# A change to a kernel

A Trainium2 kernel in raw Bass. Each change is traced through the code before it is run; then its result is given, and at the end why.

## The kernel

This version passes the check below. Parts that the changes do not touch are left out, as marked.

~~~python
from contextlib import ExitStack
import concourse.bass as bass
from concourse import mybir
F32 = mybir.dt.float32
BF16 = mybir.dt.bfloat16
F16 = mybir.dt.float16
I32 = mybir.dt.int32
ALU = mybir.AluOpType
ACT = mybir.ActivationFunctionType
AX = mybir.AxisListType.X
AXY = mybir.AxisListType.XY
P = 128
CK = 121
KC = 6
TWO_PI = 6.283185307179586
TWO_PI_HI = 6.28125
TWO_PI_LO = TWO_PI - TWO_PI_HI
ROUND = 1.5 * 2.0 ** 23
PI_BELOW = 3.1415925
W_SCALE = 64.0
# ... lines 21 to 28 stand in the diff
def weave(a, w, every, lead=0):
    for _ in range(lead):
        next(w, None)
    for _ in a:
        for _ in range(every):
            next(w, None)
    for _ in w:
        pass
def build_kernel(nc, x, ctx_in, Wq, bq, Wk, bk, Wv, bv, Wo, bo, theta, phi, theta_noise, phi_noise, out):
    B, L, D = x.shape
    N = 722
    H = 16
    DH = D // H
    DC = D // P
    G = H // DC
    HH = H // 2
    NH = 2 * B
    NP = CK * KC
    HALF = N // 2
    SCALE = float(DH) ** -0.5
    NCAND = 8 * PIECES
    cuts = [N * i // PIECES for i in range(PIECES + 1)]
    assert D == DC * P and tuple(ctx_in.shape[2:]) == (KC, DC, CK)
    PHASES = range(-1, NH + 2)
    two, one, k_use = {}, {}, {}
    for i in PHASES:
# ... lines 55 to 57 left out
        if odd:
            if b < 0:
                use(one, ("xT", 0))
            if b + 1 < B:
                for half in range(2):
                    for m in range(2):
                        use(one, ("k", b + 1, m, half))
                        use(k_use, (b + 1, m, half))
                if b >= 0:
                    use(one, ("xT", b + 1))
# ... lines 68 to 70 left out
            if 0 <= b - 1 < B:
                use(one, ("x2T", b - 1))
                use(one, ("ffn", b - 1, 0))
                use(one, ("ffn", b - 1, 1))
        else:
            if b < B:
                for m in (2, 3):
                    for half in range(2):
                        use(one, ("k", b, m, half))
                        use(k_use, (b, m, half))
# ... lines 81 to 87 left out
        if 0 <= i - 1 < NH:
            use(two, ("tau", i - 1))
# ... lines 90 to 92 left out
        for h in range(G, HH):
# ... lines 94 to 96 left out
    with es:
        def sb(name, shape, dt=F32):
            return es.enter_context(nc.sbuf_tensor(name, shape, dt))
        def sem(name):
            return es.enter_context(nc.semaphore(name))
        wq, wo = sb("wq", [P, DC, D]), sb("wo", [P, DC, D])
        wk2, wv2 = sb("wk2", [P, 2, DC, D], F16), sb("wv2", [P, 2, DC, D], F16)
        wcos, wsin = sb("wcos", [P, DC, D]), sb("wsin", [P, DC, D])
        ctx_f = sb("ctx_f", [P, 3, DC, CK])
        ctx2 = sb("ctx2", [P, 2, DC, NP], F16)
        k_f = sb("k_f", [P, 2, HALF])
        ks = sb("ks", [P, 2, 2, N], F16)
        kst = sb("kst", [P, 3, HH, NP], F16)
        qn = sb("qn", [L, H, 3 * DH], F16)
        qst = sb("qst", [P, 2, H, L], F16)
        tt = sb("tt", [L, HH, 3], F16)
        t_rest = sb("t_rest", [L, 2, HH])
        v = sb("v", [P, 3, KC, D // 2])
# ... lines 115 to 121 stand in the diff
        bk_c, bv_c = sb("bk_c", [P, DC]), sb("bv_c", [P, DC])
        bq2 = sb("bq2", [1, 2, D], F16)
        one16 = sb("one16", [1, L], F16)
        bo_b = sb("bo_b", [L, D])
        xq, xr, x1, att = (sb(n, [L, D]) for n in ("xq", "xr", "x1", "att"))
        sq = sb("sq", [L, 2, D])
        q_f, x2n = sq[:, 0, :], sq[:, 1, :]
# ... lines 129 to 137 stand in the diff
        again_m = sb("again_m", [P, 1])
        again_i = sb("again_i", [P, 1], I32)
        count, inv_count, new_sum, delta = (sb(n, [L, 1]) for n in ("count", "inv_count", "new_sum", "delta"))
# ... lines 141 to 146 stand in the diff
        wv_f = s_flat[:, HH * N:HH * N + DC * D].rearrange("p (c n) -> p c n", c=DC)
        v_flat = v[:, :, :, :].rearrange("p a k n -> p (a k n)")
        noise_c = v_flat[:, 0:DC * D].rearrange("p (c n) -> p c n", c=DC)
        ctx_first = s_flat[:, DC * D:DC * D + 3 * DC * CK].rearrange("p (k c n) -> p k c n", k=3, c=DC)
        noise_s = s_flat[:, HH * N + DC * D:HH * N + 2 * DC * D].rearrange("p (c n) -> p c n", c=DC)
        bq_r = att[0:1, :]
        turns = pT[:, :, :, :].rearrange("p a c n -> p (a c n)")[:, 0:DC * D].rearrange("p (c n) -> p c n", c=DC)
        ring2 = es.enter_context(nc.psum_tensor("ring2", [P, 2, 2, 512], F32))
        ring1 = es.enter_context(nc.psum_tensor("ring1", [P, 3, 512], F32))
        mix_bank = es.enter_context(nc.psum_tensor("mix_bank", [P, 512], F32))
        mix_ps, flag_ps = mix_bank[:, 0:L], mix_bank[0:1, P:P + HH]
        in_xq, in_xr, in_bias, in_bo = (sem(n) for n in ("in_xq", "in_xr", "in_bias", "in_bo"))
        in_ctx = [sem(f"in_ctx{n}") for n in range(3)]
        in_first = [sem(f"in_first{n}") for n in range(3)]
        kst_in = [sem(f"kst_in{n}") for n in range(2)]
        in_wk, in_wq, in_wv, in_wo = (sem(n) for n in ("in_wk", "in_wq", "in_wv", "in_wo"))
        in_angle = [sem("in_theta"), sem("in_phi")]
        stored = sem("stored")
        pool_const, dve_const, bq_ready, four_ready = (sem(n) for n in ("pool_const", "dve_const", "bq_ready", "four_ready"))
        split_ready, weight_step, angle_step, angle_ready, ffn_w = (
            sem(n) for n in ("split_ready", "weight_step", "angle_step", "angle_ready", "ffn_w"))
        two_full, two_read, one_full, one_read = (sem(n) for n in ("two_full", "two_read", "one_full", "one_read"))
# ... lines 169 to 176 stand in the diff
        res_ready, x1_ready, sqsum_ready, root_ready, y_ready = (
            sem(n) for n in ("res_ready", "x1_ready", "sqsum_ready", "root_ready", "y_ready"))
        def seen1(key):
            return one[key] + 1
        def seen2(key):
            return two[key] + 1
        def st_unit(i, g, c):
# ... lines 184 to 186 left out
        def _(sp):
            def weight(dst, src, done):
                sp.dma_start(dst, src.rearrange("(c p) n -> p c n", p=P)).then_inc(done, 16)
# ... lines 190 to 197 left out
            def load_xq(b):
                if b > 0:
                    sp.wait_ge(one_read, seen1(("xT", b - 1)))
# ... lines 201 to 205 left out
            def stack_k(b, m):
                half = 2 * b + m // 2
                n = DC * b + m
                if half >= 3:
                    sp.wait_ge(two_full, two["st", half - 3, 1, KC // 2 - 1] + 1)
                sp.wait_ge(one_read, seen1(("k", b, m, 1)))
                for j in range(G):
                    rows, head = slice(DH * j, DH * (j + 1)), G * (m % 2) + j
                    for at in (0, 2 * DH):
                        sp.dma_start(kst[at:at + DH, half % 3, head, 0:N], ks[rows, n % 2, 0, :]).then_inc(kst_in[n % 2], 16)
                sp.wait_ge(k_lo_ready, k_use[b, m, 1] + 1)
                for j in range(G):
                    rows, head = slice(DH * j, DH * (j + 1)), G * (m % 2) + j
                    sp.dma_start(kst[DH:2 * DH, half % 3, head, 0:N], ks[rows, n % 2, 1, :]).then_inc(kst_in[n % 2], 16)
# ... lines 220 to 226 left out
            for dst, src in ((bk_c, bk), (bv_c, bv)):
                sp.dma_start(dst[:, :], src.rearrange("(m p) -> p m", p=P),
# ... lines 229 to 238 left out
            sp.dma_start(bo_b[:, :], bo.rearrange("(a n) -> a n", a=1).broadcast_to([L, D])).then_inc(in_bo, 16)
# ... lines 240 to 269 left out
        def _(pool):
            pool.memset(ident[:, :], 0.0).then_inc(pool_const, 1)
            pool.wait_ge(pool_const, 1)
            pool.affine_select(out=ident[:, :], in_=ident[:, :], compare_op=ALU.not_equal, fill=1.0,
                               base=0, pattern=[[-1, P]], channel_multiplier=1).then_inc(pool_const, 1)
            pool.wait_ge(pool_const, 2)
            pool.tensor_scalar(ident16[:, :], ident[:, 0:L], 1.0, None, ALU.mult).then_inc(pool_const, 1)
            pool.wait_ge(pool_const, 3)
            pool.memset(ones[:, :], 1.0).then_inc(pool_const, 1)
# ... lines 279 to 281 left out
            pool.memset(kst[0:96, :, :, N:NP], 0.0).then_inc(pool_const, 1)
            pool.wait_ge(pool_const, 6)
            def fours(n):
                pool.memset(kst[96:99, n, :, :], T_SCALE).then_inc(four_ready, 1)
                pool.wait_ge(four_ready, n + 1)
            def low_ctx(b, kc):
# ... lines 288 to 290 left out
                pool.tensor_tensor(ctx2[:, 1, :, at], ctx_f[:, n % 3, :, :], ctx2[:, 0, :, at],
                                   ALU.subtract).then_inc(ctx_lo_ready, 1)
                pool.wait_ge(ctx_lo_ready, n + 1)
            def low_k(b, m, half):
                n, u = DC * b + m, k_use[b, m, half]
                at = slice(HALF * half, HALF * (half + 1))
                pool.wait_ge(one_read, seen1(("k", b, m, half)))
                pool.tensor_tensor(ks[:, n % 2, 1, at], k_f[:, u % 2, :], ks[:, n % 2, 0, at],
                                   ALU.subtract).then_inc(k_lo_ready, 1)
                pool.wait_ge(k_lo_ready, u + 1)
            def low_q(b):
                pool.wait_ge(one_read, seen1(("q", b)))
                pool.tensor_tensor(qn[:, :, 2 * DH:3 * DH], q_f.rearrange("p (h d) -> p h d", h=H),
                                   qn[:, :, 0:DH], ALU.subtract).then_inc(q_lo_ready, 1)
                pool.wait_ge(q_lo_ready, b + 1)
            def residual(b):
# ... lines 307 to 309 left out
                pool.tensor_tensor(xr[:, :], xr[:, :], bo_b[:, :], ALU.add).then_inc(res_ready, 1)
                pool.wait_ge(res_ready, b + 1)
            def attended_x(b):
# ... lines 313 to 315 left out
                pool.tensor_tensor(x1[:, :], att[:, :], xr[:, :], ALU.add).then_inc(x1_ready, 1)
                pool.wait_ge(x1_ready, b + 1)
            def sum_squares(b):
                pool.wait_ge(one_read, seen1(("ffn", b, 1)))
                pool.tensor_tensor(sq[:, 1, :], sq[:, 0, :], sq[:, 1, :], ALU.add).then_inc(sqsum_ready, 1)
                pool.wait_ge(sqsum_ready, b + 1)
            def y_of(b):
                pool.wait_ge(root_ready, b + 1)
                pool.tensor_tensor(att[:, :], x1[:, :], sq[:, 0, :], ALU.add).then_inc(y_ready, 1)
                pool.wait_ge(y_ready, b + 1)
            def split_tau(i):
                n = 5 * i
# ... lines 328 to 334 stand in the diff
                pool.tensor_tensor(t_rest[:, 1, :], t_rest[:, 0, :], tt[:, :, 0], ALU.subtract).then_inc(tau_step, 1)
                pool.wait_ge(tau_step, n + 3)
                pool.tensor_scalar(tt[:, :, 1], t_rest[:, 1, :], 1.0, None, ALU.mult).then_inc(tau_step, 1)
                pool.wait_ge(tau_step, n + 4)
                pool.tensor_tensor(tt[:, :, 2], t_rest[:, 1, :], tt[:, :, 1], ALU.subtract).then_inc(tau_step, 1)
                pool.wait_ge(tau_step, n + 5)
                pool.sem_inc(tau_split, 1)
            pool.wait_ge(in_bias, 48)
            pool.tensor_scalar(bq_r, bq_r, W_SCALE, None, ALU.mult).then_inc(bq_ready, 1)
            pool.wait_ge(bq_ready, 1)
            pool.tensor_scalar(bq2[:, 0, :], bq_r, 1.0, None, ALU.mult).then_inc(bq_ready, 1)
            pool.wait_ge(bq_ready, 2)
            pool.tensor_tensor(bq2[:, 1, :], bq_r, bq2[:, 0, :], ALU.subtract).then_inc(bq_ready, 1)
            pool.wait_ge(bq_ready, 3)
            for i in PHASES:
                b, odd = divmod(i, 2)
                attended = 0 <= i - 1 < NH
                if odd:
# ... lines 353 to 355 left out
                    if attended:
# ... lines 357 to 365 left out
                else:
# ... lines 367 to 369 left out
                    if attended:
# ... lines 371 to 386 left out
        def _(pe):
# ... lines 388 to 397 left out
            def three_terms(psum, lhs, w, done):
                for c in range(DC):
                    for n, (i, j) in enumerate(((0, 0), (0, 1), (1, 0))):
                        last = nc.tensor.matmul(psum, lhs(c, i), w(c, j), start=(c == 0 and n == 0),
                                                stop=(c == DC - 1 and n == 2))
                    if c == DC - 1:
                        last.then_inc(done, 1)
                    yield
            def k_of(b, m, half):
                if m == 0 and b == 0 and half == 0:
                    pe.wait_ge(split_ready, 1)
                pe.wait_ge(ctx_lo_ready, KC * b + KC // 2 * (half + 1))
                psum = slot1(("k", b, m, half))[:, 0:HALF]
                yield from three_terms(psum, lambda c, i: wk2[:, i, c, m * P:(m + 1) * P],
                                       lambda c, j: ctx2[:, j, c, half * HALF:(half + 1) * HALF], one_full)
            def v_of(b, kc):
# ... lines 414 to 416 left out
                yield from three_terms(psum, lambda c, i: ctx2[:, i, c, kc * CK:(kc + 1) * CK],
                                       lambda c, j: wv2[:, j, c, :], one_full)
            def transpose_x(key, src):
                psum = slot1(key)
                for c in range(DC):
                    last = nc.tensor.transpose(psum[:, c * L:(c + 1) * L], src[:, c * P:(c + 1) * P], ident[0:L, 0:L])
                last.then_inc(one_full, 1)
            def xT_of(b):
                pe.wait_ge(xn_ready, b + 1)
                transpose_x(("xT", b), xq)
                yield
            def q_of(b):
# ... lines 429 to 431 left out
                pe.wait_ge(one_read, seen1(("xT", b)))
                psum = slot1(("q", b))[0:L, :]
                for c in range(DC):
                    nc.tensor.matmul(psum, xT[:, c, :], wq[:, c, :], start=(c == 0), stop=False)
                    yield
                nc.tensor.matmul(psum, one16[:, :], bq2[:, 0, :], start=False, stop=False)
                nc.tensor.matmul(psum, one16[:, :], bq2[:, 1, :], start=False, stop=True).then_inc(one_full, 1)
                yield
            def o_of(b):
                if b == 0:
                    pe.wait_ge(in_wo, 16)
                pe.wait_ge(aT_ready, DC * (b + 1))
                psum = slot1(("o", b))[0:L, :]
                for c in range(DC):
                    last = nc.tensor.matmul(psum, aT[:, c, :], wo[:, c, :], start=(c == 0), stop=(c == DC - 1))
                    if c == DC - 1:
                        last.then_inc(one_full, 1)
                    yield
            def ffn_of(b):
                pe.wait_ge(x2n_ready, b + 1)
                transpose_x(("x2T", b), x2n)
                yield
                if b == 0:
                    pe.wait_ge(ffn_w, 2)
                pe.wait_ge(one_read, seen1(("x2T", b)))
                for n, w in enumerate((wcos, wsin)):
                    psum = slot1(("ffn", b, n))[0:L, :]
                    for c in range(DC):
                        last = nc.tensor.matmul(psum, x2T[:, c, :], w[:, c, :], start=(c == 0), stop=(c == DC - 1))
                        if c == DC - 1:
                            last.then_inc(one_full, 1)
# ... lines 463 to 469 stand in the diff
                    if h % G == 0:
                        n = DC * b + 2 * part + h // G
                        pe.wait_ge(kst_in[n % 2], 16 * 3 * G * (n // 2 + 1))
                    if h == 0:
                        pe.wait_ge(two_read, seen2(("qT", b, part)))
                    psum = slot2(("s", i, h))
                    for half in range(2):
                        last = nc.tensor.matmul(psum[0:L, half, 0:HALF], qst[0:3 * DH, b % 2, HH * part + h, :],
                                                kst[0:3 * DH, i % 3, h, half * HALF:(half + 1) * HALF],
                                                start=True, stop=True)
                    last.then_inc(two_full, 1)
                    yield
            def transpose_q(b):
                pe.wait_ge(q_lo_ready, b + 1)
                for part in range(2):
                    psum = slot2(("qT", b, part))
                    for h in range(HH):
                        last = nc.tensor.matmul(psum[0:3 * DH, h // G, (h % G) * L:(h % G + 1) * L],
                                                qn[:, HH * part + h, :], ident16[0:L, :], start=True, stop=True)
                    last.then_inc(two_full, 1)
                    yield
            def mix(i, g, c2):
                if c2 == 0:
                    pe.wait_ge(aT_ready, 2 * i + g)
# ... lines 494 to 496 left out
                for c in range(2):
                    kc = 2 * c2 + c
                    for j in range(G):
                        last = nc.tensor.matmul(mix_ps[DH * j:DH * (j + 1), :],
# ... lines 501 to 503 left out
                last.then_inc(mix_done, 1)
            def attend(i):
                b, part = divmod(i, 2)
                pe.wait_ge(tau_split, i + 1)
                pe.wait_ge(verified, i + 1)
                if i < 3:
                    pe.wait_ge(four_ready, i + 1)
                psum = slot2(("tau", i))
                for h in range(HH):
                    last = nc.tensor.matmul(psum[96:99, h // G, (h % G) * L:(h % G + 1) * L], tt[:, h, :],
                                            ident16[0:L, :], start=True, stop=True)
                last.then_inc(two_full, 1)
                yield
                pe.wait_ge(two_read, seen2(("tau", i)))
                before = None
                for g in range(2):
                    for c2 in range(KC // 2):
                        psum = slot2(("st", i, g, c2))
                        for c in range(2):
                            kc = 2 * c2 + c
                            for j in range(G):
                                last = nc.tensor.matmul(psum[0:CK, c, j * L:(j + 1) * L],
                                                        kst[0:99, i % 3, G * g + j, kc * CK:(kc + 1) * CK],
                                                        qst[0:99, b % 2, HH * part + G * g + j, :],
                                                        start=True, stop=True)
                        last.then_inc(two_full, 1)
                        yield
                        if before:
                            mix(*before)
                            yield
                        before = (i, g, c2)
                mix(*before)
                yield
            def chain(*parts):
                for part in parts:
                    yield from part
            def run(steps, n):
                for _ in range(n):
                    next(steps, None)
            pe.wait_ge(pool_const, 6)
            for i in PHASES:
                b, odd = divmod(i, 2)
                attended, scored = 0 <= i - 1 < NH, i + 1 < NH
                early = scores(i + 1, range(G)) if scored else iter(())
                late = scores(i + 1, range(G, HH)) if scored else iter(())
                units = attend(i - 1) if attended else iter(())
                if odd:
                    if b < 0:
                        run(xT_of(0), 1)
                    if b + 1 < B:
                        for half in range(2):
                            for m in range(2):
                                run(k_of(b + 1, m, half), 4)
                        if b >= 0:
                            run(xT_of(b + 1), 1)
                        run(q_of(b + 1), 5)
                    fill = ffn_of(b - 1) if 0 <= b - 1 < B else iter(())
                    run(fill, 5)
                    if b + 1 < B:
                        run(transpose_q(b + 1), 2)
                    run(early, 2)
                    if attended:
                        sum_flags(i - 1)
                    run(fill, 4)
                    run(early, 2)
                    run(units, 15)
                    run(late, 4)
                else:
                    if b < B:
                        for m in (2, 3):
                            for half in range(2):
                                run(k_of(b, m, half), 4)
                    fill = chain(*[v_of(b, kc) for kc in range(KC)]) if b < B else iter(())
                    run(fill, 12)
                    run(early, 2)
                    run(fill, 4)
                    if attended:
                        sum_flags(i - 1)
                    run(early, 2)
                    run(units, 15)
                    weave(late, fill, 2)
                    if b > 0:
                        run(o_of(b - 1), 4)
        @block.scalar
        def _(act):
            def full1(key):
                act.wait_ge(one_full, one[key] + 1)
                return ring1[:, one[key] % 3, :]
# ... lines 592 to 596 left out
            def k_of(b, m, half):
                n, u = DC * b + m, k_use[b, m, half]
                src = full1(("k", b, m, half))[:, 0:HALF]
                at = slice(HALF * half, HALF * (half + 1))
                if n >= 2 and half == 0:
                    act.wait_ge(kst_in[n % 2], 16 * 3 * G * (n // 2))
                nc.scalar.activation(ks[:, n % 2, 0, at], src, ACT.Identity, bias=bk_c[:, m:m + 1],
                                     scale=1.0 / W_SCALE)
                if u >= 2:
                    act.wait_ge(k_lo_ready, u - 1)
                nc.scalar.activation(k_f[:, u % 2, :], src, ACT.Identity, bias=bk_c[:, m:m + 1],
                                     scale=1.0 / W_SCALE).then_inc(one_read, 1)
# ... lines 609 to 629 left out
            def xT_of(b):
                copy(xT[:, :, :], full1(("xT", b))[:, 0:DC * L].rearrange("p (m l) -> p m l", m=DC))\
# ... lines 632 to 642 left out
            def qT_of(b):
                for part in range(2):
# ... lines 645 to 647 left out
                    dst = qst[0:3 * DH, b % 2, HH * part:HH * (part + 1), :]
# ... lines 649 to 654 left out
            def ln_sd(b, mv, sd, stat, done):
                act.wait_ge(stat, b + 1)
                nc.scalar.activation(sd[:, 0:1], mv[:, 1:2], ACT.Sqrt, bias=eps_t[:, :]).then_inc(done, 1)
            def x2T_of(b):
                copy(x2T[:, :, :], full1(("x2T", b))[:, 0:DC * L].rearrange("p (m l) -> p m l", m=DC))\
# ... lines 660 to 670 left out
            def score(i, h):
                src = full2(("s", i, h))
                if h == 0 and i == 1:
                    act.wait_ge(angle_step, 7)
                if h == 0 and i >= 2:
                    act.wait_ge(verified, i - 1)
                copy(S[0:L, HH * (i % 2) + h, :].rearrange("p (a n) -> p a n", a=2),
                     src[0:L, :, 0:HALF]).then_inc(two_read, 1)
            def mixed(i, g):
# ... lines 680 to 696 stand in the diff
                dst = qst[96:99, b % 2, HH * part:HH * (part + 1), :]
                copy(dst.rearrange("p (a j) l -> p a (j l)", a=2), src).then_inc(two_read, 1)
                if i == 0:
                    act.wait_ge(angle_ready, 2)
                for g in range(2):
                    for c2 in range(KC // 2):
# ... lines 703 to 706 left out
                        nc.scalar.activation(pT[0:CK, u % 3, :, :], src, ACT.Relu).then_inc(two_read, 1)
# ... lines 708 to 710 left out
            def run(steps, n):
                for _ in range(n):
                    next(steps, None)
            for dst, src, done in ((wk_f, Wk, in_wk), (wq[:, :, :], Wq, in_wq)):
                act.dma_start(dst, src.rearrange("(c p) n -> p c n", p=P)).then_inc(done, 16)
            act.wait_ge(dve_const, 1)
            ln_sd(0, mv1, sd1, ln1_stat, ln1_sd)
            for kc in range(KC):
                high_ctx(0, kc)
            act.wait_ge(in_bias, 48)
# ... lines 721 to 727 stand in the diff
                    if b + 1 < B:
                        k_of(b + 1, 0, 0)
# ... lines 730 to 750 stand in the diff
                        square(b - 1, 0)
                    if scored:
                        for h in range(G):
                            score(i + 1, h)
                            if h == 2 and 0 <= b - 1 < B:
                                square(b - 1, 1)
                    elif 0 <= b - 1 < B:
                        square(b - 1, 1)
                    if attended:
                        attend(i - 1)
                    if scored:
                        for h in range(G, HH):
                            score(i + 1, h)
                else:
                    if b < B:
                        k_of(b, 2, 0)
# ... lines 767 to 785 stand in the diff
                        ln_sd(b + 1, mv1, sd1, ln1_stat, ln1_sd)
                    if i == 2:
                        for n, w in enumerate((wcos, wsin)):
                            act.wait_ge(angle_ready, n + 1)
                            nc.scalar.activation(w[:, :, :], w[:, :, :], ACT.Sin).then_inc(ffn_w, 1)
                    for h in range(G):
# ... lines 792 to 795 left out
                    if attended:
                        attend(i - 1)
                    for h in range(G, HH):
# ... lines 799 to 806 left out
        def _(dve):
            done = [0]
            def after(n):
                dve.wait_ge(step, n)
            def counted(ins):
                ins.then_inc(step, 1)
                done[0] += 1
                return done[0]
            def stats(b, src, st, mv, stat):
                n = counted(nc.vector.bn_stats(st[:, :], src[:, :]))
                after(n)
                nc.vector.bn_aggr(mv[:, :], st[:, :]).then_inc(stat, 1)
            def normalise(b, src, mv, sd, dst, sd_done, ready):
                dve.wait_ge(sd_done, b + 1)
                n = counted(nc.vector.reciprocal(sd[:, 1:2], sd[:, 0:1]))
                after(n)
                nc.vector.tensor_scalar(dst, src[:, :], mv[:, 0:1], sd[:, 1:2],
                                        ALU.subtract, ALU.mult).then_inc(ready, 1)
            def ln1_stats(b):
                dve.wait_ge(in_xq, 16 * (b + 1))
                stats(b, xq, st1, mv1, ln1_stat)
            def ln1_apply(b):
                normalise(b, xq, mv1, sd1, xq[:, :], ln1_sd, xn_ready)
            def maxes(i, h):
                dve.wait_ge(two_read, seen2(("s", i, h)))
                for n in range(PIECES):
# ... lines 833 to 854 stand in the diff
                    after(n_mask)
                    n_fold = counted(nc.vector.tensor_tensor(fold[:, :, 2:2 + E // 2], over[:, :, 0:E // 2],
                                                             over[:, :, E // 2:E], ALU.add))
                    after(n_dif)
                    counted(nc.vector.reduce_sum(f_sum[:, :], dif[:, :, 0:E], AX))
                    after(n_fold)
                    n_count = counted(nc.vector.reduce_sum(n_over[:, :], fold[:, :, 0:2 + E // 2], AX))
                    after(n_count)
                    n = counted(nc.vector.reciprocal(step_t[:, :], n_over[:, :]))
                    after(n)
# ... lines 865 to 874 stand in the diff
                dve.wait_ge(fix, n + 1)
                nc.vector.reciprocal(inv_count[:, :], count[:, :]).then_inc(fix, 1)
                dve.wait_ge(fix, n + 2)
                nc.vector.scalar_tensor_tensor(delta[:, :], total, -1.0, inv_count[:, :],
                                               ALU.add, ALU.mult).then_inc(fix, 1)
# ... lines 880 to 894 stand in the diff
                nc.vector.transpose(againT[:, :], again[:, :]).then_inc(fix, 1)
                dve.wait_ge(fix, n + 2)
                nc.vector.reduce_max(again_m[:, :], againT[:, :], AX).then_inc(fix, 1)
                dve.wait_ge(fix, n + 3)
                nc.vector.tensor_copy(again_i[:, :], again_m[:, :]).then_inc(fix, 1)
                dve.wait_ge(fix, n + 4)
                left = [dve.value_load(again_i[32 * q:32 * q + 1, 0:1], min_val=0, max_val=1) for q in range(P // 32)]
                with dve.If(left[0] + left[1] + left[2] + left[3] > 0):
                    with dve.Fori(0, NEWTON_MAX) as _:
                        dve.sem_clear(fix)
# ... lines 905 to 911 stand in the diff
                nc.vector.tensor_tensor(t_rest[:, 1, :], t_rest[:, 0, :], tt[:, :, 0], ALU.subtract).then_inc(fix, 1)
                dve.wait_ge(fix, 3)
                nc.vector.tensor_scalar(tt[:, :, 1], t_rest[:, 1, :], 1.0, None, ALU.mult).then_inc(fix, 1)
                dve.wait_ge(fix, 4)
                nc.vector.tensor_tensor(tt[:, :, 2], t_rest[:, 1, :], tt[:, :, 1], ALU.subtract).then_inc(fix, 1)
                dve.wait_ge(fix, 5)
            def settle(i):
                dve.sem_clear(check_step)
                dve.wait_ge(flag_sum, i + 1)
                nc.vector.scalar_tensor_tensor(flag_bits[:, :], flag_ps, 0.0, bit[:, :], ALU.is_gt, ALU.mult,
                                               accum_out=flag_code[:, :]).then_inc(check_step, 1)
                dve.wait_ge(check_step, 1)
                nc.vector.tensor_copy(flag_i[:, :], flag_code[:, :]).then_inc(check_step, 1)
                dve.wait_ge(check_step, 2)
                todo = dve.value_load(flag_i[0:1, 0:1], min_val=0, max_val=2 ** HH - 1)
                with dve.If(todo > 0):
                    dve.wait_ge(tau_split, i + 1)
                    for h in range(HH):
                        with dve.If((todo >> h) & 1 > 0):
                            refine(i, h)
                    split_again(i)
                dve.sem_inc(verified, 1)
# ... lines 934 to 940 left out
            def angles(i, w, noise, shift):
# ... lines 942 to 947 left out
                link(nc.vector.scalar_tensor_tensor(w[:, :, :], w[:, :, :], shift, noise, ALU.add, ALU.add))
                yield
                link(nc.vector.tensor_scalar(turns, w[:, :, :], 1.0 / TWO_PI, ROUND, ALU.mult, ALU.add))
                link(nc.vector.tensor_scalar(turns, turns, ROUND, None, ALU.subtract))
                link(nc.vector.scalar_tensor_tensor(w[:, :, :], turns, -TWO_PI_HI, w[:, :, :], ALU.mult, ALU.add))
                link(nc.vector.scalar_tensor_tensor(w[:, :, :], turns, -TWO_PI_LO, w[:, :, :], ALU.mult, ALU.add))
                link(nc.vector.tensor_scalar(w[:, :, :], w[:, :, :], PI_BELOW, -PI_BELOW, ALU.min, ALU.max))
                dve.sem_inc(angle_ready, 1)
                yield
            def low_ctx(kc):
                at = slice(CK * kc, CK * (kc + 1))
                src = ctx_f[:, kc, :, :] if kc < 3 else ctx_first[:, kc - 3, :, :]
                dve.wait_ge(ctx_hi_ready, kc + 1)
                nc.vector.tensor_tensor(ctx2[:, 1, :, at], src, ctx2[:, 0, :, at], ALU.subtract).then_inc(ctx_lo_ready, 1)
            def split_weight(n, w2, w_f, loaded):
                dve.wait_ge(loaded, 16)
                nc.vector.tensor_scalar(w2[:, 0, :, :], w_f, W_SCALE, None, ALU.mult).then_inc(weight_step, 1)
                dve.wait_ge(weight_step, n + 1)
# ... lines 966 to 972 stand in the diff
                 counted(nc.vector.memset(fold[:, :, 0:2], TINY))][-1]
            after(n)
            ln1_stats(0)
            ln1_apply(0)
            split_weight(0, wk2, wk_f, in_wk)
            for kc in range(KC):
                low_ctx(kc)
            cosine, sine = angles(0, wcos, noise_c, TWO_PI / 4), angles(1, wsin, noise_s, 0.0)
            next(cosine)
            next(cosine)
            next(sine)
            split_weight(1, wv2, wv_f, in_wv)
            for i in range(NH):
# ... lines 986 to 998 stand in the diff
                    next(sine)
            settle(NH - 1)
            ln2_stats(B - 1)
            ln2_apply(B - 1)
_INS = ["x", "ctx_1024", "L0_xattn_Wq", "L0_xattn_bq", "L0_xattn_Wk", "L0_xattn_bk", "L0_xattn_Wv", "L0_xattn_bv",
        "L0_xattn_Wo", "L0_xattn_bo", "L0_ffn_theta", "L0_ffn_phi", "L0_ffn_theta_noise", "L0_ffn_phi_noise"]
def kernel(**inputs):
# ... lines 1006 to 1010 left out
    for name in _INS:
        a = np.asarray(inputs[name])
        if name == "ctx_1024":
            a = np.pad(a, ((0, 0), (0, CK * KC - a.shape[1]), (0, 0)))
            a = a.reshape(a.shape[0], KC, CK, -1, P).transpose(0, 4, 1, 3, 2)
# ... lines 1016 to 1022 left out
~~~

## The check

Each version is built for the chip and then run in the instruction-level simulator with its race detector on. The run must end, and the outputs must be finite and agree with the reference within bounds. A version can fail by a data race, a semaphore race, a deadlock, NaN or inf, wrong values, a read of memory that it has not written, or a refusal by the build. The simulator fills memory that was never written with NaN and refuses most reads of bytes that still belong to an earlier tile.

## Change 1, to the kernel above

~~~diff
--- before.py
+++ after.py
@@ -21,8 +21,8 @@
 T_SCALE = 4.0
 LN_EPS = 1e-5
 SUM_TOL = 1e-5
-PIECES = 12
-RANKS = (3, 5, 8, 8)
+PIECES = 16
+RANKS = (2, 4, 6, 8)
 NEWTON_MAX = 28
 TINY = 2.0 ** -20
 SCRATCH = 2048
@@ -115,7 +115,7 @@
         S = sb("S", [P, H, N])
         pT = sb("pT", [P, 3, 2, G * L])
         aT = sb("aT", [P, DC, L])
-        xT, x2T = sb("xT", [P, DC, L]), sb("x2T", [P, DC, L])
+        xT = x2T = sb("xT", [P, DC, L])
         ident = sb("ident", [P, P])
         ident16 = sb("ident16", [P, L], F16)
         ones = sb("ones", [L, 1])
@@ -129,9 +129,9 @@
         cand = sb("cand", [L, HH, NCAND])
         dif, over = sb("dif", [L, HH, NCAND]), sb("over", [L, HH, NCAND], BF16)
         fold = sb("fold", [L, HH, 2 + NCAND // 2], BF16)
-        neg_tau = sb("neg_tau", [L, 2, HH])
-        f_sum, step_t, n_over, row_sum, excess = (sb(n, [L, HH]) for n in ("f_sum", "step_t", "n_over", "row_sum", "excess"))
-        zero, above = sb("zero", [L, 1]), sb("above", [L, 1])
+        tau = sb("tau", [L, 2, HH])
+        f_sum, step_t, n_over, n_now, n_edge = (sb(n, [L, HH]) for n in ("f_sum", "step_t", "n_over", "n_now", "n_edge"))
+        zero, minus = sb("zero", [L, 1]), sb("minus", [L, 1])
         bit, flag_bits = sb("bit", [1, HH]), sb("flag_bits", [1, HH])
         flag_code, flag_i = sb("flag_code", [1, 1]), sb("flag_i", [1, 1], I32)
         again, againT = sb("again", [P, 32]), sb("againT", [P, 32])
@@ -141,6 +141,7 @@
         eps_t = sb("eps_t", [L, 1])
         st1, mv1, sd1 = sb("st1", [L, 6]), sb("mv1", [L, 2]), sb("sd1", [L, 2])
         st2, mv2, sd2 = sb("st2", [L, 6]), sb("mv2", [L, 2]), sb("sd2", [L, 2])
+        relu_row = dif[:, :, :].rearrange("p g n -> p (g n)")[:, 0:N]
         mask_row = over[:, :, :].rearrange("p g n -> p (g n)")[:, 0:N]
         s_flat = S[:, :, :].rearrange("p h n -> p (h n)")
         wk_f = s_flat[:, 0:DC * D].rearrange("p (c n) -> p c n", c=DC)
@@ -169,8 +170,8 @@
         ctx_hi_ready, ctx_lo_ready, k_lo_ready, q_lo_ready = (
             sem(n) for n in ("ctx_hi_ready", "ctx_lo_ready", "k_lo_ready", "q_lo_ready"))
         mix_done, aT_ready = sem("mix_done"), sem("aT_ready")
-        tau_ready, relu_done, flag_ready, flag_sum, verified, tau_step, tau_split = (
-            sem(n) for n in ("tau_ready", "relu_done", "flag_ready", "flag_sum", "verified", "tau_step", "tau_split"))
+        tau_ready, flag_ready, flag_sum, verified, tau_step, tau_split = (
+            sem(n) for n in ("tau_ready", "flag_ready", "flag_sum", "verified", "tau_step", "tau_split"))
         step, fix, check_step = sem("step"), sem("fix"), sem("check_step")
         ln1_stat, ln1_sd, xn_ready = sem("ln1_stat"), sem("ln1_sd"), sem("xn_ready")
         ln2_stat, ln2_sd, x2n_ready = sem("ln2_stat"), sem("ln2_sd"), sem("x2n_ready")
@@ -328,7 +329,7 @@
                 pool.wait_ge(tau_ready, i + 1)
                 if i > 0:
                     pool.wait_ge(two_full, two["tau", i - 1] + 1)
-                pool.tensor_scalar(t_rest[:, 0, :], neg_tau[:, i % 2, :], 1.0 / T_SCALE, None, ALU.mult).then_inc(tau_step, 1)
+                pool.tensor_scalar(t_rest[:, 0, :], tau[:, i % 2, :], -1.0 / T_SCALE, None, ALU.mult).then_inc(tau_step, 1)
                 pool.wait_ge(tau_step, n + 1)
                 pool.tensor_scalar(tt[:, :, 0], t_rest[:, 0, :], 1.0, None, ALU.mult).then_inc(tau_step, 1)
                 pool.wait_ge(tau_step, n + 2)
@@ -463,7 +464,9 @@
                         yield
             def sum_flags(i):
                 pe.wait_ge(flag_ready, i + 1)
-                nc.tensor.matmul(flag_ps, ones[:, :], excess[:, :], start=True, stop=True).then_inc(flag_sum, 1)
+                nc.tensor.matmul(flag_ps, ones[:, :], n_over[:, :], start=True, stop=False)
+                nc.tensor.matmul(flag_ps, minus[:, :], n_now[:, :], start=False, stop=False)
+                nc.tensor.matmul(flag_ps, ones[:, :], n_edge[:, :], start=False, stop=True).then_inc(flag_sum, 1)
             def scores(i, heads):
                 b, part = divmod(i, 2)
                 for h in heads:
@@ -680,17 +683,6 @@
                 act.wait_ge(mix_done, KC // 2 * (2 * i + g + 1))
                 m = 2 * (i % 2) + g
                 nc.scalar.activation(aT[:, m, :], mix_ps, ACT.Identity, bias=bv_c[:, m:m + 1]).then_inc(aT_ready, 1)
-            def check(i):
-                act.wait_ge(tau_ready, i + 1)
-                for h in range(HH):
-                    row = S[0:L, HH * (i % 2) + h, :]
-                    nc.scalar.activation(row, row, ACT.Relu, bias=neg_tau[:, i % 2, h:h + 1],
-                                         accum_out=row_sum[:, h:h + 1]).then_inc(relu_done, 1)
-                    if h == HH - 1:
-                        act.wait_ge(relu_done, HH * (i + 1))
-                        nc.scalar.activation(excess[:, :], row_sum[:, :], ACT.Relu,
-                                             bias=above[:, :]).then_inc(flag_ready, 1)
-                    yield
             def attend(i):
                 b, part = divmod(i, 2)
                 src = full2(("tau", i))[96:99, :, 0:G * L]
@@ -721,7 +713,6 @@
             for i in PHASES:
                 b, odd = divmod(i, 2)
                 attended, scored = 0 <= i - 1 < NH, i + 1 < NH
-                checks = check(i - 1) if attended else iter(())
                 if odd:
                     if b < 0:
                         xT_of(0)
@@ -730,21 +721,16 @@
                         k_of(b + 1, 1, 0)
                     if 0 <= b - 1 < B:
                         ln_sd(b - 1, mv2, sd2, ln2_stat, ln2_sd)
-                    run(checks, 2)
                     if b + 1 < B:
                         k_of(b + 1, 0, 1)
-                    run(checks, 1)
                     if b + 1 < B:
                         k_of(b + 1, 1, 1)
                         if b >= 0:
                             xT_of(b + 1)
-                    run(checks, 2)
                     if b + 1 < B:
                         q_of(b + 1)
-                    run(checks, 2)
                     if 0 <= b - 1 < B:
                         x2T_of(b - 1)
-                    run(checks, 1)
                     if b + 1 < B:
                         qT_of(b + 1)
                     if 0 <= b - 1 < B:
@@ -767,19 +753,14 @@
                         k_of(b, 2, 1)
                     if 0 <= b - 2 < B:
                         root(b - 2)
-                    run(checks, 2)
                     if b < B:
                         k_of(b, 3, 0)
-                    run(checks, 1)
                     if b < B:
                         k_of(b, 3, 1)
-                    run(checks, 1)
                     if b < B:
                         v_of(b, 0)
-                    run(checks, 2)
                     if b < B:
                         v_of(b, 1)
-                    run(checks, 2)
                     if b < B:
                         v_of(b, 2)
                     if b + 1 < B:
@@ -833,22 +814,20 @@
                     last = nc.vector.max(cand[:, h, 8 * n:8 * n + 8],
                                          S[0:L, HH * (i % 2) + h, cuts[n]:cuts[n + 1]])
                 return counted(last)
-            def thresholds(i, found, between):
-                t = neg_tau[:, i % 2, :]
+            def thresholds(i, found):
+                t = tau[:, i % 2, :]
                 t4 = t.rearrange("p (g a c) -> p g a c", a=1, c=1)
                 pieces = cand[:, :, :].rearrange("p g (n r) -> p g n r", r=8)
                 after(found)
                 n = counted(nc.vector.tensor_reduce(f_sum[:, :], pieces[:, :, :, 0:2], AXY, ALU.add))
                 after(n)
-                n = counted(nc.vector.tensor_scalar(t, f_sum[:, :], -1.0, -1.0 / (2 * PIECES), ALU.add, ALU.mult))
+                n = counted(nc.vector.tensor_scalar(t, f_sum[:, :], -1.0, 1.0 / (2 * PIECES), ALU.add, ALU.mult))
                 for turn, ranks in enumerate(RANKS):
-                    if turn == 1:
-                        between()
                     E = PIECES * ranks
                     after(n)
                     n = counted(nc.vector.tensor_tensor(
                         dif[:, :, 0:E].rearrange("p g (n r) -> p g n r", r=ranks), pieces[:, :, :, 0:ranks],
-                        t4.broadcast_to([L, HH, PIECES, ranks]), ALU.add))
+                        t4.broadcast_to([L, HH, PIECES, ranks]), ALU.subtract))
                     after(n)
                     n_mask = counted(nc.vector.tensor_scalar(over[:, :, 0:E], dif[:, :, 0:E], 0.0, None, ALU.is_ge))
                     n_dif = counted(nc.vector.tensor_scalar(dif[:, :, 0:E], dif[:, :, 0:E], 0.0, None, ALU.max))
@@ -865,10 +844,21 @@
                     n = counted(nc.vector.scalar_tensor_tensor(step_t[:, :], f_sum[:, :], -1.0, step_t[:, :],
                                                                ALU.add, ALU.mult))
                     after(n)
-                    last = nc.vector.tensor_tensor(t, t, step_t[:, :], ALU.subtract)
+                    last = nc.vector.tensor_tensor(t, t, step_t[:, :], ALU.add)
                     if turn < len(RANKS) - 1:
                         n = counted(last)
                 last.then_inc(tau_ready, 1)
+                dve.wait_ge(tau_ready, i + 1)
+                n = counted(nc.vector.tensor_tensor(
+                    over[:, :, :].rearrange("p g (n r) -> p g n r", r=8), pieces,
+                    t4.broadcast_to([L, HH, PIECES, 8]), ALU.is_ge))
+                after(n)
+                n_edge_at = counted(nc.vector.tensor_reduce(
+                    n_edge[:, :], over[:, :, :].rearrange("p g (n r) -> p g n r", r=8)[:, :, :, 7], AX, ALU.add))
+                n = counted(nc.vector.tensor_tensor(fold[:, :, 2:2 + NCAND // 2], over[:, :, 0:NCAND // 2],
+                                                    over[:, :, NCAND // 2:NCAND], ALU.add))
+                after(n)
+                nc.vector.reduce_sum(n_now[:, :], fold[:, :, :], AX).then_inc(flag_ready, 1)
             def newton(p, t, n, total):
                 nc.vector.tensor_scalar(mask_row, p, 0.0, None, ALU.is_gt, ALU.add,
                                         accum_out=count[:, :]).then_inc(fix, 1)
@@ -880,15 +870,18 @@
                 dve.wait_ge(fix, n + 3)
                 nc.vector.tensor_scalar(delta[:, :], delta[:, :], 0.0, None, ALU.max).then_inc(fix, 1)
                 dve.wait_ge(fix, n + 4)
-                nc.vector.tensor_tensor(t, t, delta[:, :], ALU.subtract).then_inc(fix, 1)
+                nc.vector.tensor_tensor(t, t, delta[:, :], ALU.add).then_inc(fix, 1)
                 nc.vector.scalar_tensor_tensor(p, p, delta[:, :], zero[:, :].broadcast_to([L, N]),
                                                ALU.subtract, ALU.max, accum_out=new_sum[:, :]).then_inc(fix, 1)
                 dve.wait_ge(fix, n + 6)
                 return n + 6
             def refine(i, h):
-                p, t = S[0:L, HH * (i % 2) + h, :], neg_tau[:, i % 2, h:h + 1]
+                p, t = relu_row, tau[:, i % 2, h:h + 1]
                 dve.sem_clear(fix)
-                n = newton(p, t, 0, row_sum[:, h:h + 1])
+                nc.vector.scalar_tensor_tensor(p, S[0:L, HH * (i % 2) + h, :], t, zero[:, :].broadcast_to([L, N]),
+                                               ALU.subtract, ALU.max, accum_out=new_sum[:, :]).then_inc(fix, 1)
+                dve.wait_ge(fix, 1)
+                n = newton(p, t, 1, new_sum[:, :])
                 n = newton(p, t, n, new_sum[:, :])
                 nc.vector.tensor_scalar(again[0:L, 0:1], new_sum[:, :], 1.0 + SUM_TOL, None, ALU.is_gt).then_inc(fix, 1)
                 dve.wait_ge(fix, n + 1)
@@ -905,7 +898,7 @@
                         newton(p, t, 0, new_sum[:, :])
             def split_again(i):
                 dve.sem_clear(fix)
-                nc.vector.tensor_scalar(t_rest[:, 0, :], neg_tau[:, i % 2, :], 1.0 / T_SCALE, None, ALU.mult).then_inc(fix, 1)
+                nc.vector.tensor_scalar(t_rest[:, 0, :], tau[:, i % 2, :], -1.0 / T_SCALE, None, ALU.mult).then_inc(fix, 1)
                 dve.wait_ge(fix, 1)
                 nc.vector.tensor_scalar(tt[:, :, 0], t_rest[:, 0, :], 1.0, None, ALU.mult).then_inc(fix, 1)
                 dve.wait_ge(fix, 2)
@@ -966,7 +959,7 @@
                 nc.vector.scalar_tensor_tensor(w2[:, 1, :, :], w_f, W_SCALE, w2[:, 0, :, :],
                                                ALU.mult, ALU.subtract).then_inc(split_ready, 1)
             nc.vector.memset(eps_t[:, :], LN_EPS).then_inc(dve_const, 1)
-            nc.vector.memset(above[:, :], -(1.0 + SUM_TOL)).then_inc(dve_const, 1)
+            nc.vector.memset(minus[:, :], -1.0).then_inc(dve_const, 1)
             for h in range(HH):
                 counted(nc.vector.memset(bit[:, h:h + 1], float(2 ** h)))
             n = [counted(nc.vector.memset(again[:, :], 0.0)), counted(nc.vector.memset(zero[:, :], 0.0)),
@@ -986,13 +979,15 @@
                 b, odd = divmod(i, 2)
                 for h in range(HH):
                     found = maxes(i, h)
+                    if h == 2 and i > 0:
+                        settle(i - 1)
                     if h == 1 and odd and b >= 1:
                         ln2_stats(b - 1)
                     if h == 4 and odd and b >= 1:
                         ln2_apply(b - 1)
                     if h == 4 and not odd and b + 1 < B:
                         ln1_stats(b + 1)
-                thresholds(i, found, lambda: settle(i - 1) if i > 0 else None)
+                thresholds(i, found)
                 if not odd and b + 1 < B:
                     ln1_apply(b + 1)
                 if i == 0:
~~~

### Trace

1. Hunks in diff order.
   - Constants: `PIECES` 12 to 16, `RANKS` to (2, 4, 6, 8); `NCAND` goes from 96 to 128.
   - `xT = x2T`: one SBUF buffer for two names.
   - `neg_tau` becomes `tau`; `row_sum`, `excess`, `above` give way to `n_now`, `n_edge`, `minus`.
   - `relu_row` is a view of `dif`.
   - Semaphore `relu_done` is gone.
   - `split_tau`: sign moved into the multiplier.
   - `sum_flags`: one matmul into `flag_ps` becomes three.
   - ACT `check` and its `run(checks, ...)` calls are removed; `flag_ready` moves to DVE.
   - `thresholds`: sign flips, no `between`, and a count appended at the end.
   - `newton`, `refine`, `split_again`: sign flips, and the relu is recomputed into `relu_row`.
   - Preamble: `minus` memset to -1.
   - Main DVE loop: `settle(i - 1)` moves from inside `thresholds(i)` to `h == 2`.

2. Sizes. `relu_row` needs 722 elements; `dif` has 8 * 128 = 1024. `mask_row` takes 722 of the 1024 in `over`. `cand` and `dif` each grow by 1024 bytes per partition, `over` by 512, `fold` by 256: 2816 in all, less 16*L bytes from the shared `xT`. `L` is not printed, so the total cannot be formed. The pieces are 45 or 46 wide, enough for `max` of 8.

3. Does the shared `xT` lose data? On ACT in an odd phase the order is `xT_of(b + 1)`, `q_of(b + 1)`, `x2T_of(b - 1)`. PE's last q matmul carries `.then_inc(one_full, 1)`. ACT's `q_of` body is left out, but its job is to read the q slot of `ring1` through `full1`. With that wait, the `x2T` write follows PE's last read of `xT`. The next `xT` write comes after both `square` calls, whose slots PE fills once it has read `x2T`. PE waits on `seen1(("x2T", b))` before the ffn matmuls. No fault shows here.

4. Flags: `n_over` is the count before the last step, `n_now` the count after it, `n_edge` the candidates of rank 8 still above tau. The sum `n_over - n_now + n_edge` is zero when the support is settled. The three matmuls have start True, False, False on the same columns, which the Trainium skill (PSUM) describes as one accumulation group. `minus` is written under `dve_const` long before. In `thresholds`, `n_edge_at` is not waited on by name, but `after(n)` waits for a later count on `step` from the same engine, and that includes it. The last `reduce_sum` increments `flag_ready` after that wait. Closed.

5. Could settling in the middle of `maxes` spoil buffers? `settle(i - 1)` writes `dif`, `over`, `tau[:, (i-1) % 2]` and `t_rest`, while `maxes(i)` writes only `cand`. `thresholds(i)` reuses `n_over` and `n_now` after `settle(i - 1)` has waited on `flag_sum`. Closed.

6. `mix_bank` holds both `mix_ps` and `flag_ps`. Formerly `flag_ready` came from ACT, behind ACT's reads of `mix_ps` in the preceding `attend`. Now it comes from DVE. In phase i = NH, PE has no k, v or early score work, and `sum_flags(NH - 1)` waits only on `flag_ready` >= NH. In phase NH - 1, PE ends with the last `mix` of `attend(NH - 2)` and has no `o_of`. DVE reaches that `flag_ready` without a printed wait on `aT_ready`. So ACT's last read of `mix_ps` and PE's flag write into the same bank are not ordered by any printed line. This is a possible bank conflict, late in the run.

7. Where does `settle` now wait, and on what? `settle(i - 1)` does `dve.wait_ge(flag_sum, i)`. PE supplies that in phase i through `sum_flags(i - 1)`. So everything PE does in phase i before `sum_flags` must not need DVE work that lies after `h == 2` of loop i.
   - i = 1 (b = 0, odd): PE runs the k, xT and q work of image 1, then `fill = iter(())` because b - 1 = -1, then `transpose_q(1)` and two early scores. `xT_of(1)` waits `xn_ready` >= 2, from `ln1_apply(1)` after `thresholds(0)` in loop 0. That is met. `sum_flags(0)` is issued and `settle(0)` passes.
   - i = 2 (b = 1, even): PE runs k, v and two early scores before `sum_flags(1)`. Scores (3, 0) and (3, 1) need the slots of scores (2, 6) and (2, 7), which ACT reads at the end of phase 1. None of it needs later DVE work in loop 2. It passes.

8. i = 3 (b = 1, odd). PE: `fill = ffn_of(b - 1)` is `ffn_of(0)`, then `run(fill, 5)`, and only later `sum_flags(i - 1)`. The first step of `ffn_of(0)` is `pe.wait_ge(x2n_ready, b + 1)`, which is `x2n_ready` >= 1. Who raises it? `x2n` is made by `ln2_apply(0)`; the DVE loop calls `ln2_apply(b - 1)` under `if h == 4 and odd and b >= 1`, so the first call is in loop 3 at h = 4. `ln2_stats(0)` runs at h = 1 of the same loop, so no earlier result exists.

9. DVE in loop 3: maxes for h = 0 and h = 1, then `ln2_stats(0)`, then maxes for h = 2 and `settle(2)`. There `dve.wait_ge(flag_sum, 3)` blocks. `flag_sum` stands at 2, since its third increment is the last matmul of `sum_flags(2)`, behind `run(fill, 5)` on PE.

10. Can another path break it? PE is one instruction stream and sits at `x2n_ready` >= 1. DVE is one stream and sits at `flag_sum` >= 3, two heads before `ln2_apply(0)`. The body of `ln2_apply` is left out, but it is the only caller shown that can normalise `x2n`, and `normalise` ends in `.then_inc(ready, 1)`. ACT can run `ln_sd(0, mv2, ...)` but then waits for PE's x2T transpose. The old code met this: `settle(i - 1)` ran from `between()` at turn 1 of `thresholds(i)`, after all eight heads and so after `ln2_apply`.

11. Does the run reach i = 3? It needs B >= 2. `stack_k` has `if half >= 3`, with `half = 2 * b + m // 2`, and the `b + 1 < B` branches exist for several images, so B = 1 is unlikely.

12. Ranking. The wait cycle at phase 3, PE on `x2n_ready` and DVE on `flag_sum`, does not depend on timing and comes first. The unordered bank access of step 6 lies in phase NH, which is never reached. The forecast is a deadlock.

Verdict before the run: it deadlocks (chance of passing: 3 in 100).

### Result

The version deadlocked.

~~~text
DeadlockException: Deadlock detected!
simulate(): machine quiescent with 9 timeline(s) still parked — deadlock:
  Core 0: PE waits for DVE, DVE waits for PE.
  The program has branches, so an instruction said to be still to come may never run.
  Core 0: PE is stuck at I-2246 (EventSemaphore, just before kernel.py:423): x2n_ready (Sem152) is 0 and must be >= 1. DVE I-10695 (TensorScalarPtr, kernel.py:804) would add 1, but comes 422 instructions after I-9782, where DVE is stuck; 7 more instructions would add to it.
  Core 0: DVE is stuck at I-9782 (TensorScalarPtr, kernel.py:914): flag_sum (Sem140) is 2 and must be >= 3. PE I-2288 (Matmult, kernel.py:469) would add 1, but comes 34 instructions after I-2246, where PE is stuck; 13 more instructions would add to it.
  Core 0: PL is stuck at I-853 (TensorTensor, kernel.py:321): one_read (Sem131) is 39 and must be >= 42. ACT I-6124 (Activation, kernel.py:599) would add 1, but ACT is stuck at it; 120 more instructions would add to it.
  Core 0: SP is stuck at I-253 (EventSemaphore, just before kernel.py:216): two_full (Sem128) is 50 and must be >= 63. PE I-2267 (Matmult, kernel.py:490) would add 1, but comes 18 instructions after I-2246, where PE is stuck; 205 more instructions would add to it.
  Core 0: ACT is stuck at I-6124 (Activation, kernel.py:599): one_full (Sem130) is 39 and must be >= 40.
~~~

## Trying a fix

Steps 8 to 10 found it: PE parks at `x2n_ready` 0 of 1, DVE at `flag_sum` 2 of 3 in `settle(2)`, ahead of `ln2_apply(0)`. `settle` must follow that call. Step 6's unordered `mix_bank` access, hidden until phase NH, needs a wait on `aT_ready`.

~~~diff
--- before.py
+++ after.py
@@ -465,4 +465,5 @@
             def sum_flags(i):
                 pe.wait_ge(flag_ready, i + 1)
+                pe.wait_ge(aT_ready, 2 * i)
                 nc.tensor.matmul(flag_ps, ones[:, :], n_over[:, :], start=True, stop=False)
                 nc.tensor.matmul(flag_ps, minus[:, :], n_now[:, :], start=False, stop=False)
@@ -980,6 +981,4 @@
                 for h in range(HH):
                     found = maxes(i, h)
-                    if h == 2 and i > 0:
-                        settle(i - 1)
                     if h == 1 and odd and b >= 1:
                         ln2_stats(b - 1)
@@ -988,4 +987,6 @@
                     if h == 4 and not odd and b + 1 < B:
                         ln1_stats(b + 1)
+                    if h == 4 and i > 0:
+                        settle(i - 1)
                 thresholds(i, found)
                 if not odd and b + 1 < B:
~~~

`ln2_apply(0)` now precedes `settle(2)`, so PE can finish `fill` and issue `sum_flags(2)`. The scores for heads up to 4 were issued a phase earlier. At `sum_flags(i)` the count 2 * i names both halves of `attend(i - 1)`, whose mixes PE has already issued, so the new wait likely adds no cycle. No space is added. Left-out ACT lines and the flag arithmetic in later phases remain the risk. Chance of passing: 85 in 100.

The patched version passed the check.

The run confirms that moving `settle(i - 1)` behind `ln2_apply(b - 1)` cures the cycle; no chip ran it. The `aT_ready` wait was not tested alone, so step 6 remains unproven. By the printed lines, even loops did not need the later place. The forecast's "finish `fill`" is wrong: `run(fill, 5)` precedes `sum_flags(2)`, and `run(fill, 4)` follows it.

## Why change 1 failed

The deciding rule is in the code: each engine's stream meets its waits in order, so a wait must not stand ahead of work that the awaited engine needs first. A chip would hang as well, as the Trainium skill on hangs describes for unsatisfiable semaphore waits.

The trace in hindsight. The forecast was right, by the real cause. Steps 8 and 9 decided it. Step 10 rested partly on the left-out body of `ln2_apply`; the message confirms a DVE increment of `x2n_ready` behind the stuck wait. Step 11 guessed at B >= 2; one `x2n_ready` increment plus 7 more gives B = 8, and the third `flag_sum` increment plus 13 more gives NH = 16. The possible second fault, in step 6, was not reached in the failing version. The patched version orders that access, because `aT_ready` >= 2 * i covers both ACT reads of every earlier `attend`. The space sum in step 2 stayed open, but the build went through.

To carry over. When a wait on another engine's result moves earlier in one engine's stream, list what that other engine must wait for before it gives the result, and check in each phase kind, with the first image that reaches it, that none of it comes, directly or through a third engine, from behind the moved wait.
